# A change to a kernel

A Trainium2 kernel in raw Bass. Each change is traced through the code before it is run; then its result is given, and at the end why.

## The inputs

The reference program's inputs, by name, type and shape:

~~~text
L0_attn_x: float32 [4, 512, 128]
L0_attn_w_qkv: float32 [384, 128]
L0_attn_w_out: float32 [128, 128]
L0_attn_b_out: float32 [128]
L0_ffn_ln1_w: float32 [4, 128]
L0_ffn_ln2_w: float32 [4, 128]
L0_ffn_wq: float32 [4, 128, 1024]
L0_ffn_wk: float32 [4, 128, 256]
L0_ffn_wv: float32 [4, 128, 256]
L0_ffn_wo: float32 [4, 1024, 128]
L0_ffn_wr: float32 [4, 128, 8]
L0_ffn_wg: float32 [4, 8, 128, 256]
L0_ffn_wu: float32 [4, 8, 128, 256]
L0_ffn_wd: float32 [4, 8, 256, 128]
L1_attn_ln1_w: float32 [2, 128]
L1_attn_ln1_b: float32 [2, 128]
L1_attn_ln2_w: float32 [2, 128]
L1_attn_ln2_b: float32 [2, 128]
L1_attn_WQ: float32 [2, 8, 128, 16]
L1_attn_WK: float32 [2, 8, 128, 16]
L1_attn_WV: float32 [2, 8, 128, 16]
L1_attn_gn_w: float32 [2, 128]
L1_attn_gn_b: float32 [2, 128]
L1_attn_WG: float32 [2, 128, 128]
L1_attn_WO: float32 [2, 128, 128]
L1_attn_ffn_w1: float32 [2, 128, 512]
L1_attn_ffn_b1: float32 [2, 512]
L1_attn_ffn_w2: float32 [2, 512, 128]
L1_attn_ffn_b2: float32 [2, 128]
L1_ffn_W_A: float32 [8, 64, 128]
L1_ffn_W_B: float32 [8, 256, 64]
L1_ffn_W_up: float32 [8, 256, 128]
L1_ffn_W_down: float32 [8, 128, 256]
L2_attn_Wq: float32 [1024, 128]
L2_attn_Wk: float32 [1024, 128]
L2_attn_Wv: float32 [1024, 128]
L2_attn_Wo: float32 [128, 1024]
L2_attn_q_gamma: float32 [64]
L2_attn_q_beta: float32 [64]
L2_attn_k_gamma: float32 [64]
L2_attn_k_beta: float32 [64]
L2_ffn_Wq: float32 [128, 128]
L2_ffn_Wk: float32 [128, 128]
L2_ffn_Wv: float32 [128, 128]
L2_ffn_Wo: float32 [128, 128]
L2_ffn_bo: float32 [128]
L2_ffn_Wr: float32 [128, 8]
L2_ffn_We1: float32 [8, 128, 512]
L2_ffn_be1: float32 [8, 512]
L2_ffn_We2: float32 [8, 512, 128]
L2_ffn_be2: float32 [8, 128]
L2_ffn_ln1_g: float32 [128]
L2_ffn_ln1_b: float32 [128]
L2_ffn_ln2_g: float32 [128]
L2_ffn_ln2_b: float32 [128]
L3_attn_w_qkv: float32 [384, 128]
L3_attn_w_o: float32 [128, 128]
L3_ffn_weights: float32 [128, 128]
L3_ffn_scale: float32 [128]
L3_ffn_bias: float32 [128]
~~~

## The kernel

This version passes the check below. Parts that the changes do not touch are left out, as marked.

~~~python
import numpy as np
import concourse.bass as bass
from concourse import mybir
from contextlib import ExitStack, contextmanager, nullcontext
F32 = mybir.dt.float32
BF16 = mybir.dt.bfloat16
ACT = mybir.ActivationFunctionType
ALU = mybir.AluOpType
AX = mybir.AxisListType
B, S, D = 4, 512, 128
T = B * S
CH = 512
NC = T // CH
P = 128
# ... lines 15 to 18 left out
def stage(nc, names):
    with ExitStack() as held:
# ... lines 21 to 23 left out
        for sem in sems.values():
            nc.gpsimd.sem_clear(sem)
        nc.all_engine_barrier()
class Chain:
    def __init__(self, eng, sem, per_round=0, round_=0):
        self.eng, self.sem, self.n, self.base = eng, sem, 0, round_ * per_round
        self.per_round = per_round
    def add(self, ins):
        ins.then_inc(self.sem, 1)
        self.n += 1
        return self.n
    def wait(self, n=None):
        self.eng.wait_ge(self.sem, self.base + (self.n if n is None else n))
    def link(self, ins):
        self.add(ins)
        self.wait()
    def close(self):
        assert self.n == self.per_round, (self.n, self.per_round)
def load_columns(nc, pairs):
    with stage(nc, "loaded") as (block, s):
        @block.sync
        def _(sp):
            for out, src in pairs:
                sp.dma_start(out, src).then_inc(s["loaded"], 16)
            sp.wait_ge(s["loaded"], 16 * len(pairs))
def norm_stage(nc, m, src, dst, eps, rms=False, weight=None, bias=None, clip=None,
               residual=None, add=None):
    pre = clip or residual is not None or add is not None
    xc, sq, rstd = m.tmp1, m.tmp2, m.tmp3
    mean_bank, var_bank = (lambda c: m.psum[:, c, :]), (lambda c: m.psum[:, 4 + c, :])
    col = lambda t, c: t[:, c * CH:(c + 1) * CH]
    with stage(nc, "clipped mean_ready centred squared var_ready log_ready rstd_ready v_step") as (block, s):
        @block.tensor
        def _(pe):
            if not rms:
                for c in range(NC):
                    if pre:
                        pe.wait_ge(s["clipped"], c + 1)
                    nc.tensor.matmul(mean_bank(c), m.mean_w[:], col(src, c), start=True, stop=True)\
                        .then_inc(s["mean_ready"], 1)
            for c in range(NC):
                pe.wait_ge(s["squared"], c + 1)
                nc.tensor.matmul(var_bank(c), m.mean_w[:], col(sq, c), start=True, stop=True)\
                    .then_inc(s["var_ready"], 1)
        @block.scalar
        def _(act):
            for c in range(NC):
                if rms and clip:
                    act.wait_ge(s["clipped"], c + 1)
                elif not rms:
                    act.wait_ge(s["centred"], c + 1)
                nc.scalar.activation(col(sq, c), col(src if rms else xc, c), ACT.Square).then_inc(s["squared"], 1)
            for c in range(NC):
                act.wait_ge(s["var_ready"], c + 1)
                nc.scalar.activation(col(rstd, c), var_bank(c), ACT.Ln, bias=m.eps[eps]).then_inc(s["log_ready"], 1)
                act.wait_ge(s["log_ready"], c + 1)
                nc.scalar.activation(col(rstd, c), col(rstd, c), ACT.Exp, scale=-0.5).then_inc(s["rstd_ready"], 1)
        @block.vector
        def _(dve):
            step = Chain(dve, s["v_step"])
            if pre:
                for c in range(NC):
                    if clip:
                        last = nc.vector.tensor_scalar(col(src, c), col(src, c), clip, -clip, ALU.min, ALU.max)
                    if clip and residual is not None:
                        step.link(last)
                    if residual is not None:
                        last = nc.vector.tensor_tensor(col(src, c), col(src, c), col(residual, c), ALU.add)
                    if add is not None:
                        last = nc.vector.tensor_scalar(col(src, c), col(src, c), add, None, ALU.add)
                    last.then_inc(s["clipped"], 1)
            for c in range(NC):
                if not rms:
                    dve.wait_ge(s["mean_ready"], c + 1)
                    nc.vector.tensor_tensor(col(xc, c), col(src, c), mean_bank(c), ALU.subtract)\
# ... lines 99 to 103 left out
            for c in range(NC):
                dve.wait_ge(s["rstd_ready"], c + 1)
                if rms:
                    nc.vector.scalar_tensor_tensor(col(dst, c), col(src, c), weight, col(rstd, c), ALU.mult, ALU.mult)
                elif weight is None:
                    nc.vector.tensor_tensor(col(dst, c), col(xc, c), col(rstd, c), ALU.mult)
                else:
                    step.link(nc.vector.tensor_tensor(col(rstd, c), col(xc, c), col(rstd, c), ALU.mult))
                    nc.vector.tensor_scalar(col(dst, c), col(rstd, c), weight, bias, ALU.mult, ALU.add)
def linear_attention_stage(nc, m, a):
    H, HD = 16, 8
    NT = S // P
# ... lines 116 to 119 left out
    ke = m.tmp3[:, 0:CH].rearrange("p (t n) -> p t n", t=NT)
# ... lines 121 to 125 left out
    with stage(nc, "q_ps kv_ps q_min q_exp k_min k_exp q_done k_done v_step sums_ps sums_done "
                   "num_ps o_done y_ps y_done") as (block, s):
        @block.tensor
        def _(pe):
            for b in range(B):
# ... lines 131 to 136 left out
                for t in range(NT):
# ... lines 138 to 141 left out
                for t in range(NT):
                    nc.tensor.matmul(m.psum[:, 3, 0:128], kv[:, t, 0:128], kv[:, t, 128:256],
                                     start=t == 0, stop=t == NT - 1)
                for t in range(NT):
                    last = nc.tensor.matmul(m.psum[:, 4, 0:128], kv[:, t, 0:128], m.ones[:],
                                            start=t == 0, stop=t == NT - 1)
# ... lines 148 to 152 left out
                pe.wait_ge(s["o_done"], b + 1)
                nc.tensor.matmul(m.psum[:, 7, :], wo, o, start=True, stop=True).then_inc(s["y_ps"], 1)
        @block.scalar
        def _(act):
            for b in range(B):
                act.wait_ge(s["q_min"], b + 1)
                nc.scalar.activation(qe, qe, ACT.Exp).then_inc(s["q_exp"], 1)
                act.wait_ge(s["k_min"], b + 1)
                nc.scalar.activation(ke, ke, ACT.Exp).then_inc(s["k_exp"], 1)
        @block.vector
        def _(dve):
            step = Chain(dve, s["v_step"])
            kps = m.psum[:, 1:3, :].rearrange("p g (t n) -> p (g t) n", t=2)
            for b in range(B):
                dve.wait_ge(s["q_ps"], b + 1)
                if b:
                    dve.wait_ge(s["num_ps"], b)
                nc.vector.tensor_scalar(qe, m.psum[:, 0, :], 0.0, None, ALU.min).then_inc(s["q_min"], 1)
                dve.wait_ge(s["kv_ps"], b + 1)
                nc.vector.tensor_scalar(ke, kps[:, :, 0:128], 0.0, None, ALU.min).then_inc(s["k_min"], 1)
                nc.vector.tensor_copy(kv[:, 0:NT, 128:256], kps[:, :, 128:256])
                dve.wait_ge(s["q_exp"], b + 1)
                nc.vector.scalar_tensor_tensor(q, m.psum[:, 0, :], 0.0, qe, ALU.max, ALU.add).then_inc(s["q_done"], 1)
                dve.wait_ge(s["k_exp"], b + 1)
                nc.vector.scalar_tensor_tensor(kv[:, 0:NT, 0:128], kps[:, :, 0:128], 0.0, ke, ALU.max, ALU.add)\
                    .then_inc(s["k_done"], 1)
                dve.wait_ge(s["sums_ps"], b + 1)
                nc.vector.tensor_tensor(kvm, m.psum[:, 3, 0:128], m.block8[:], ALU.mult)
                nc.vector.tensor_tensor(ksm, m.psum[:, 4, 0:128], m.block8[:], ALU.mult).then_inc(s["sums_done"], 1)
                dve.wait_ge(s["num_ps"], b + 1)
                step.link(nc.vector.tensor_scalar(rden, m.psum[:, 5, :], 1e-6, None, ALU.add))
                step.link(nc.vector.reciprocal(rden, rden))
                if b:
                    dve.wait_ge(s["y_ps"], b)
                nc.vector.tensor_tensor(o, m.psum[:, 6, :], rden, ALU.mult).then_inc(s["o_done"], 1)
                dve.wait_ge(s["y_ps"], b + 1)
                nc.vector.scalar_tensor_tensor(m.s[:, b * CH:(b + 1) * CH], m.psum[:, 7, :], bo,
                                               m.x[:, b * CH:(b + 1) * CH], ALU.add, ALU.add)
class SoftmaxShape:
    def __init__(self, rows, stacks, causal, rope, q_scale, y_scale):
        self.rows, self.stacks, self.causal, self.rope = rows, stacks, causal, rope
        self.q_scale, self.y_scale = q_scale, y_scale
        self.per_stack = P // rows
        self.v_cols = rows if rope else P
        at = 0
        self.at = {}
        for name, width in (("k", P), ("kr", P * rope), ("q", P * stacks), ("qr", P * stacks * rope),
                            ("v", self.v_cols), ("wo", P * stacks)):
            self.at[name] = at
            at += width
        self.cols = at
GROUPS = 4
UNITS = 16
def softmax_attention_stage(nc, m, sh, weights, first_group):
    NT = S // P
    tiles = lambda u: (u % NT + 1) if sh.causal else NT
    head = lambda u: u // NT
    stack = lambda u: head(u) // sh.per_stack
    rows = lambda u: slice(head(u) % sh.per_stack * sh.rows, (head(u) % sh.per_stack + 1) * sh.rows)
# ... lines 212 to 219 stand in the diff
    kT = lambda slot: m.tmp1[:, slot * CH:(slot + 1) * CH]
    qT = lambda slot, k: m.tmp2[:, (2 * slot + k) * CH:(2 * slot + k + 1) * CH]
    v = lambda slot: m.tmp1[:, 1024 + slot * CH:1024 + slot * CH + NT * sh.v_cols].rearrange("p (t n) -> p t n", t=NT)
# ... lines 223 to 235 stand in the diff
                sp.dma_start(m.w[:, slot, 0:sh.cols], weights[bass.ds(first_group + g, 1)].rearrange("o p n -> p (o n)"))\
                    .then_inc(loaded[slot], 16)
                sp.dma_start(hb(slot), m.h[:, bass.ds(b * CH, CH)]).then_inc(loaded[slot], 16)
            for slot in range(2):
# ... lines 240 to 258 stand in the diff
                    last = nc.tensor.matmul(out[:, w - P:w], m.ident_bf[:], m.causal_bf[:], start=False, stop=True)
# ... lines 260 to 267 stand in the diff
                last.then_inc(s["t_ready"], 1)
            def values(n, u, slot):
                if u % per_stack_units == 0:
                    pe.wait_ge(s["o_done"], sh.stacks * n + stack(u) + 1)
                wait_pt(pe, n, u)
                c = slice(0, sh.rows) if sh.rope else rows(u)
                for t in range(tiles(u)):
                    last = nc.tensor.matmul(m.psum[rows(u), O_BANK, u % NT * P:(u % NT + 1) * P],
# ... lines 276 to 309 stand in the diff
                                                start=k == 0, stop=k == sh.stacks - 1)
# ... lines 311 to 388 stand in the diff
NE, NT_ALL = 8, T // P
def router_stage(nc, m, kind, weights, scratch):
    v3 = lambda k: m.big[:, k * 128:(k + 1) * 128].rearrange("p (t e) -> p t e", e=NE)
    lg, eq, cand, oh1, oh2, l2 = (v3(k) for k in range(6))
    comb = m.big[:, 768:896]
    col = lambda k: m.small[:, 64 + 16 * k:80 + 16 * k]
    m1, m2, first, d, w1, w2, z, p1, p2 = (col(k) for k in range(9))
    over_e = lambda c: c.rearrange("p (t o) -> p t o", o=1).to_broadcast([P, NT_ALL, NE])
    iota = m.iota8.rearrange("p (o e) -> p o e", o=1).to_broadcast([P, NT_ALL, NE])
    n_w = 512 if kind == "norm" else NE
    load_columns(nc, [(m.w[:, 0, 0:n_w], weights)])
    with stage(nc, "logits squared sums root top exps probs comb comb_t comb_s stored v_step a_step") as (block, s):
        @block.tensor
        def _(pe):
            for t in range(NT_ALL):
                out = m.psum[:, 0, t * NE:(t + 1) * NE]
                if kind == "norm":
                    out = m.psum[:, t % 4, :]
                    if t >= 4:
                        pe.wait_ge(s["squared"], t - 3)
                nc.tensor.matmul(out, m.h[:, t * P:(t + 1) * P], m.w[:, 0, 0:n_w], start=True, stop=True)\
                    .then_inc(s["logits"], 1)
            pe.wait_ge(s["comb"], 1)
            nc.tensor.transpose(m.psum[:, 4, 0:128], comb, m.ident[:]).then_inc(s["comb_t"], 1)
        @block.scalar
        def _(act):
            if kind == "norm":
                for t in range(NT_ALL):
                    act.wait_ge(s["logits"], t + 1)
                    if t >= 4:
                        act.wait_ge(s["sums"], t - 3)
                    nc.scalar.activation(m.tmp1[:, t % 4 * CH:t % 4 * CH + CH], m.psum[:, t % 4, :], ACT.Square)\
                        .then_inc(s["squared"], 1)
                act.wait_ge(s["sums"], NT_ALL)
                nc.scalar.activation(lg, lg, ACT.Sqrt).then_inc(s["root"], 1)
            act.wait_ge(s["top"], 1)
            if kind == "double":
                nc.scalar.activation(eq, eq, ACT.Exp)
            nc.scalar.activation(d, d, ACT.Exp).then_inc(s["exps"], 1)
            if kind == "double":
                act.wait_ge(s["probs"], 1)
                nc.scalar.activation(d, d, ACT.Exp).then_inc(s["exps"], 1)
        @block.vector
        def _(dve):
            link = Chain(dve, s["v_step"]).link
            if kind == "norm":
                for t in range(NT_ALL):
                    dve.wait_ge(s["squared"], t + 1)
                    sq = m.tmp1[:, t % 4 * CH:t % 4 * CH + CH].rearrange("p (e r) -> p e r", e=NE)
                    nc.vector.tensor_reduce(lg[:, t, :], sq, AX.X, ALU.add).then_inc(s["sums"], 1)
                dve.wait_ge(s["root"], 1)
            else:
                dve.wait_ge(s["logits"], NT_ALL)
                link(nc.vector.tensor_copy(lg, m.psum[:, 0, 0:128].rearrange("p (t e) -> p t e", e=NE)))
            def best(src, largest, onehot):
                link(nc.vector.tensor_reduce(largest, src, AX.X, ALU.max))
                link(nc.vector.tensor_tensor(eq, src, over_e(largest), ALU.is_ge))
                link(nc.vector.tensor_tensor(cand, eq, iota, ALU.mult))
                link(nc.vector.tensor_reduce(first, cand, AX.X, ALU.min))
                link(nc.vector.tensor_tensor(onehot, cand, over_e(first), ALU.is_equal))
            best(lg, m1, oh1)
            link(nc.vector.scalar_tensor_tensor(l2, oh1, -1e30, lg, ALU.mult, ALU.add))
            best(l2, m2, oh2)
            if kind == "double":
                link(nc.vector.tensor_tensor(eq, lg, over_e(m1), ALU.subtract))
            link(nc.vector.tensor_tensor(d, m2, m1, ALU.subtract))
            dve.sem_inc(s["top"], 1)
            dve.wait_ge(s["exps"], 1)
            if kind == "double":
                link(nc.vector.tensor_reduce(z, eq, AX.X, ALU.add))
                link(nc.vector.reciprocal(p1, z))
                link(nc.vector.tensor_tensor(p2, d, p1, ALU.mult))
                link(nc.vector.tensor_tensor(d, p2, p1, ALU.subtract))
                dve.sem_inc(s["probs"], 1)
                dve.wait_ge(s["exps"], 2)
            link(nc.vector.tensor_scalar(w1, d, 1.0, None, ALU.add))
            link(nc.vector.reciprocal(w1, w1))
            link(nc.vector.tensor_tensor(w2, d, w1, ALU.mult))
            link(nc.vector.tensor_tensor(oh1, oh1, over_e(w1), ALU.mult))
            link(nc.vector.tensor_tensor(oh2, oh2, over_e(w2), ALU.mult))
            nc.vector.tensor_tensor(comb.rearrange("p (e t) -> p t e", e=NE), oh1, oh2, ALU.add).then_inc(s["comb"], 1)
# ... lines 470 to 472 left out
        def _(sp):
            sp.wait_ge(s["comb_s"], 1)
            sp.dma_start(scratch.rearrange("e (t k) -> (e t) k", k=P), m.big[:, 896:1024]).then_inc(s["stored"], 16)
            sp.wait_ge(s["stored"], 16)
class ExpertShape:
    def __init__(self, kind):
        self.kind = kind
        self.tiles = {"gated": 2, "lowrank": 2, "gelu": 4, "ffn": 4}[kind]
        wide = self.tiles * P
# ... lines 482 to 485 left out
        for name, width in parts:
            self.at[name] = at
            at += width
        self.cols = at
def experts_stage(nc, m, sh, weights, first, scratch):
    FT, LAG = sh.tiles, 2
# ... lines 492 to 496 left out
    rounds = lambda eng: nullcontext(0) if single else eng.Fori(0, NE // 2)
    per_load = 16 if single else 32
    w = lambda slot, name, f=0, width=P: m.w[:, slot, sh.at[name] + f * P:sh.at[name] + f * P + width]
# ... lines 500 to 508 left out
    with stage(nc, "loaded0 loaded1 low_ps low_done gu_ps act_done h_done y_mm y_done acc_done") as (block, s):
        loaded = (s["loaded0"], s["loaded1"])
        @block.sync
        def _(sp):
            def load(e, slot):
                sp.dma_start(m.w[:, slot, 0:sh.cols], weights[bass.ds(first + e, 1)].rearrange("o p n -> p (o n)"))\
                    .then_inc(loaded[slot], 16)
                if single:
                    return
                sp.dma_start(m.gates[:, slot, :], scratch[bass.ds(e, 1)].to_broadcast([P, T])).then_inc(loaded[slot], 16)
# ... lines 519 to 522 left out
            with sp.Fori(0, NE // 2 - 1) as r:
                for slot in range(2):
                    sp.wait_ge(s["acc_done"], NC * (2 * r + slot + 1) + 1)
                    load(2 * r + 2 + slot, slot)
        @block.tensor
        def _(pe):
            with rounds(pe) as r:
                for slot in range(SLOTS):
                    e = 2 * r + slot
                    pe.wait_ge(loaded[slot], per_load * r + per_load)
                    def low_rank(c):
                        if c >= 2:
                            pe.wait_ge(s["low_done"], NC * e + c - 1)
                        nc.tensor.matmul(low_bank(c), w(slot, "a", width=64), h(c), start=True, stop=True)\
                            .then_inc(s["low_ps"], 1)
                    for k in range(U + LAG):
# ... lines 539 to 556 left out
                        if k >= 0:
                            c, f = k // FT, k % FT
                            if f == 0:
                                pe.wait_ge(s["y_done"], NC * e + max(c - 1, 0) + 1)
# ... lines 561 to 564 left out
        def _(act):
            with rounds(act) as r:
                for slot in range(SLOTS):
                    e = 2 * r + slot
                    for k in range(U):
                        act.wait_ge(s["gu_ps"], U * e + k + 1)
                        if gelu:
                            if k >= 3:
                                act.wait_ge(s["y_mm"], U * e + k - 2)
                            nc.scalar.activation(hidden(k), g_bank(k), ACT.Silu if single else ACT.Gelu, bias=w(slot, "b1")[:, k % FT:k % FT + 1])\
# ... lines 575 to 580 left out
        def _(dve):
            dve.sem_inc(s["y_done"], 1)
            dve.sem_inc(s["acc_done"], 1)
            with rounds(dve) as r:
                for slot in range(SLOTS):
# ... lines 586 to 591 left out
                    for k in range(U + LAG):
                        if low and k < U and k % FT == 0:
                            if k == 0:
                                low_copy(0)
                            elif k // FT >= 1:
                                low_copy(k // FT)
                        if k < U and not gelu:
# ... lines 599 to 601 left out
                            nc.vector.tensor_tensor(hidden(k), gate_act(k), u_bank(k), ALU.mult).then_inc(s["h_done"], 1)
                        j = k - LAG
                        if j >= 0 and j % FT == FT - 1:
# ... lines 605 to 611 left out
                            if single:
                                last = nc.vector.tensor_scalar(part(c), y_bank(c), w(slot, "b2", width=1), None, ALU.add)
                            elif gelu:
                                last = nc.vector.scalar_tensor_tensor(part(c), y_bank(c), w(slot, "b2", width=1), gate,
                                                                      ALU.add, ALU.mult)
                            else:
                                last = nc.vector.tensor_tensor(part(c), y_bank(c), gate, ALU.mult)
                            last.then_inc(s["y_done"], 1)
        @block.gpsimd
        def _(pool):
            with rounds(pool) as r:
                for slot in range(SLOTS):
                    e = 2 * r + slot
                    for c in range(NC):
                        pool.wait_ge(s["y_done"], NC * e + c + 2)
                        acc = m.x[:, c * CH:(c + 1) * CH]
                        nc.gpsimd.tensor_tensor(acc, acc, part(c), ALU.add).then_inc(s["acc_done"], 1)
# ... lines 629 to 637 left out
def causal_attention_stage(nc, m, sh, weights, first_group, decays=None):
    NT, HEADS, G, ret = S // P, sh.heads, sh.groups, sh.retention
    U = HEADS * NT
    width = lambda u: (NT - u % NT) * P
    rows = lambda u: slice(u // NT * sh.rows, (u // NT + 1) * sh.rows)
    BANKS, O_BANK, MEAN_BANK, VAR_BANK, W_BANK = 3, 3, 4, 5, 6
    NORMS = 1 if ret else 2
    PROJ = 3 if ret else 2
    V_STEPS = 4 if ret else 2
    steps = G * B
    per_load = 48 if ret else 32
    col = lambda slot, name: m.w[:, slot, sh.at[name]:sh.at[name] + P]
    hb = lambda slot: m.hb[:, slot, :]
    part = lambda t, i: t[:, i * CH:(i + 1) * CH]
    qT, kT = (lambda slot: part(m.tmp1, slot)), (lambda slot: part(m.tmp1, 2 + slot))
    v = lambda slot: part(m.tmp2, slot).rearrange("p (t n) -> p t n", t=NT)
    oT, gate = part(m.tmp2, 2), part(m.tmp2, 3)
    sT = lambda u: m.p[:, u % 3, 0:width(u)]
    sq, rstd = part(m.tmp3, 0), part(m.tmp3, 1)
    xpos = lambda i: part(m.tmp4, i)
    table = lambda slot, u: (m.gates[:, slot, u // NT * CH:u // NT * CH + width(u)] if ret
                             else m.tri[:, 0:width(u)])
    block_mean = m.block16 if ret else m.block64
    with stage(nc, "loaded0 loaded1 proj_ps proj_done raw_ready mean_ps centred squared var_ps log_ready rstd_ready "
                   "normed s_ready s_done pv_done o_done gate_ps gate_done y_ready y_done v_step") as (block, s):
        loaded = (s["loaded0"], s["loaded1"])
        @block.sync
        def _(sp):
            def load(g, b, slot):
                sp.dma_start(m.w[:, slot, 0:sh.cols], weights[bass.ds(first_group + g, 1)].rearrange("o p n -> p (o n)"))\
                    .then_inc(loaded[slot], 16)
                sp.dma_start(hb(slot), m.h[:, bass.ds(b * CH, CH)]).then_inc(loaded[slot], 16)
                if ret:
                    sp.dma_start(m.gates[:, slot, :], decays[bass.ds(g, 1)].rearrange("o p n -> p (o n)"))\
                        .then_inc(loaded[slot], 16)
            for slot in range(2):
                load(0, slot, slot)
            with sp.Fori(0, G) as g:
                for slot in range(2):
                    sp.wait_ge(s["y_ready"], 4 * g + slot + 1)
                    load(g, 2 + slot, slot)
                for slot in range(2):
                    sp.wait_ge(s["y_ready"], 4 * g + slot + 3)
                    load(g + 1, slot, slot)
            for slot in range(2):
                sp.wait_ge(loaded[slot], per_load * (2 * G + 1))
        @block.tensor
        def _(pe):
# ... lines 686 to 690 left out
            with pe.Fori(0, steps // 2) as r:
                for slot in range(2):
                    n = 2 * r + slot
                    pe.wait_ge(loaded[slot], per_load * r + per_load)
                    pe.wait_ge(s["y_done"], n + 1)
                    pairs = [("q", "qr"), ("k", "kr")] if ret else [("q", "k")]
                    for i, names in enumerate(pairs):
                        if i:
                            pe.wait_ge(s["proj_done"], PROJ * n + i)
                        for j, name in enumerate(names):
                            last = nc.tensor.matmul(m.psum[:, W_BANK + j, :], col(slot, name), hb(slot),
                                                    start=True, stop=True)
                        last.then_inc(s["proj_ps"], 1)
                    pe.wait_ge(s["proj_done"], PROJ * n + PROJ - 1)
                    for t in range(NT):
                        last = nc.tensor.matmul(m.psum[:, W_BANK, t * P:(t + 1) * P], hb(slot)[:, t * P:(t + 1) * P],
                                                col(slot, "v"), start=True, stop=True)
                    last.then_inc(s["proj_ps"], 1)
                    if ret:
                        nc.tensor.matmul(m.psum[:, W_BANK + 1, :], col(slot, "wg"), hb(slot), start=True, stop=True)\
                            .then_inc(s["gate_ps"], 1)
                    else:
                        for i, x in enumerate((qT(slot), kT(slot))):
                            norm(n, i, x, x)
                        pe.wait_ge(s["normed"], NORMS * n + NORMS)
                    pe.wait_ge(s["proj_done"], PROJ * n + PROJ)
                    pe.wait_ge(s["o_done"], n + 1)
                    for u in range(U + 2):
                        if u < U:
                            if u >= BANKS:
                                pe.wait_ge(s["s_done"], U * n + u - BANKS + 1)
                            t = u % NT
                            nc.tensor.matmul(m.psum[:, u % BANKS, 0:width(u)], kT(slot)[rows(u), t * P:(t + 1) * P],
                                             qT(slot)[rows(u), t * P:CH], start=True, stop=True).then_inc(s["s_ready"], 1)
                        w = u - 2
                        if w >= 0:
                            t = w % NT
                            pe.wait_ge(s["s_done"], U * n + w + 1)
                            nc.tensor.matmul(m.psum[rows(w), O_BANK, t * P:CH], v(slot)[:, t, rows(w)], sT(w),
                                             start=t == 0, stop=t == NT - 1).then_inc(s["pv_done"], 1)
                    if ret:
                        norm(n, 0, oT, oT)
                        pe.wait_ge(s["normed"], n + 1)
                    pe.wait_ge(s["o_done"], n + 2)
                    nc.tensor.matmul(m.psum[:, W_BANK, :], col(slot, "wo"), oT, start=True, stop=True)\
                        .then_inc(s["y_ready"], 1)
        @block.scalar
        def _(act):
            with act.Fori(0, steps // 2) as r:
                for slot in range(2):
                    n = 2 * r + slot
                    if ret:
                        act.wait_ge(s["gate_ps"], n + 1)
                        nc.scalar.activation(gate, m.psum[:, W_BANK + 1, :], ACT.Silu).then_inc(s["gate_done"], 1)
                    for i in range(NORMS):
                        x = oT if ret else (qT(slot), kT(slot))[i]
# ... lines 747 to 749 left out
                        nc.scalar.activation(rstd, m.psum[:, VAR_BANK, :], ACT.Ln, bias=m.eps5).then_inc(s["log_ready"], 1)
                        act.wait_ge(s["log_ready"], NORMS * n + i + 1)
                        nc.scalar.activation(rstd, rstd, ACT.Exp, scale=-0.5).then_inc(s["rstd_ready"], 1)
                        act.wait_ge(s["normed"], NORMS * n + i + 1)
        @block.vector
        def _(dve):
            def step(r, slot, b):
                n = 2 * r + slot
                chain = Chain(dve, s["v_step"], V_STEPS, n)
                w0, w1 = m.psum[:, W_BANK, :], m.psum[:, W_BANK + 1, :]
                def norm(i, x, weight, bias):
# ... lines 761 to 763 left out
                    chain.link(nc.vector.tensor_tensor(x, x, rstd, ALU.mult))
                    last = nc.vector.tensor_scalar(x, x, weight, bias, ALU.mult, ALU.add)
                    if ret:
                        chain.link(last)
                        last = nc.vector.tensor_tensor(x, x, gate, ALU.mult)
                    last.then_inc(s["normed"], 1)
                dve.wait_ge(s["proj_ps"], PROJ * n + 1)
                if ret:
                    for i, out in enumerate((qT(slot), kT(slot))):
                        dve.wait_ge(s["proj_ps"], PROJ * n + i + 1)
                        nc.vector.tensor_tensor(out, w0, xpos(2 * i), ALU.mult)
                        chain.link(nc.vector.tensor_tensor(m.rot[:], w1, xpos(2 * i + 1), ALU.mult))
                        nc.vector.tensor_tensor(out, out, m.rot[:], ALU.add).then_inc(s["proj_done"], 1)
                else:
                    nc.vector.tensor_copy(qT(slot), w0).then_inc(s["raw_ready"], 1)
                    nc.vector.tensor_copy(kT(slot), w1).then_inc(s["raw_ready"], 1)
                    dve.wait_ge(s["raw_ready"], NORMS * n + 2)
                    dve.sem_inc(s["proj_done"], 1)
                dve.wait_ge(s["proj_ps"], PROJ * n + PROJ)
                nc.vector.tensor_copy(v(slot), w0.rearrange("p (t n) -> p t n", t=NT)).then_inc(s["proj_done"], 1)
                if not ret:
                    for i, x in enumerate((qT(slot), kT(slot))):
                        norm(i, x, m.cols[:, 8 + 2 * i:9 + 2 * i], m.cols[:, 9 + 2 * i:10 + 2 * i])
                for u in range(U):
                    dve.wait_ge(s["s_ready"], U * n + u + 1)
                    if u >= 3:
                        dve.wait_ge(s["pv_done"], U * n + u - 2)
                    nc.vector.tensor_tensor(sT(u), m.psum[:, u % BANKS, 0:width(u)], table(slot, u), ALU.mult)\
                        .then_inc(s["s_done"], 1)
                dve.wait_ge(s["pv_done"], U * n + U)
                o_copied = nc.vector.tensor_copy(oT, m.psum[:, O_BANK, :])
                o_copied.then_inc(s["o_done"], 1)
                if ret:
                    dve.wait_ge(s["o_done"], n + 2)
                    dve.sem_inc(s["raw_ready"], 1)
                    dve.wait_ge(s["gate_done"], n + 1)
                    norm(0, oT, m.w[:, slot, 7 * P:7 * P + 1], m.w[:, slot, 7 * P + 1:7 * P + 2])
                dve.wait_ge(s["y_ready"], n + 1)
                xb = m.x[:, bass.ds(b * CH, CH)]
                nc.vector.tensor_tensor(xb, w0, xb, ALU.add).then_inc(s["y_done"], 1)
                dve.wait_ge(s["y_done"], n + 2)
                chain.close()
            dve.sem_inc(s["o_done"], 1)
            dve.sem_inc(s["y_done"], 1)
# ... lines 808 to 810 left out
def sign_projection_stage(nc, m, a):
# ... lines 812 to 815 left out
    with stage(nc, "signs y_ps v_step") as (block, s):
# ... lines 817 to 822 left out
        def _(dve):
            link = Chain(dve, s["v_step"]).link
            link(nc.vector.tensor_scalar(w, w, 0.0, 2.0, ALU.is_ge, ALU.mult))
            link(nc.vector.tensor_scalar(w, w, -1.0, None, ALU.add))
            dve.sem_inc(s["signs"], 1)
            for c in range(NC):
                dve.wait_ge(s["y_ps"], c + 1)
                link(nc.vector.tensor_scalar(y(c), m.psum[:, c, :], m.cols[:, 0:1], m.cols[:, 1:2], ALU.mult, ALU.add))
                link(nc.vector.tensor_scalar(y(c), y(c), 100.0, -100.0, ALU.min, ALU.max))
                nc.vector.tensor_tensor(m.s[:, c * CH:(c + 1) * CH], x(c), y(c), ALU.add)
def build(nc, a, first=1, stages=99):
    with ExitStack() as held:
# ... lines 835 to 841 left out
        m.hb = sb("hb", [P, 2, CH])
        m.p = sb("p", [P, 3, CH])
        m.gates = sb("gates", [P, 2, T])
        m.rot = sb("rot", [P, CH])
# ... lines 846 to 851 left out
        m.psum = held.enter_context(nc.psum_tensor("psum", [P, 8, CH], F32))
# ... lines 853 to 867 left out
        if first <= 2 <= stages:
            sh = SoftmaxShape(64, 2, True, True, 1.0, 1.0)
            load_columns(nc, [(m.s[:], m.x[:])])
            with nc.Fori(0, L0_LAYERS) as layer:
# ... lines 872 to 875 left out
                softmax_attention_stage(nc, m, sh, a["l0f_attn"], layer * GROUPS)
# ... lines 877 to 881 left out
        if first <= 3 <= stages:
            load_columns(nc, [(m.s[:], m.x[:])])
            with nc.Fori(0, L1_LAYERS) as layer:
                load_columns(nc, [(m.cols[:, 0:4], flat(a["l1a_ln"], layer))])
                norm_stage(nc, m, m.x, m.h, 1e-5, weight=m.cols[:, 0:1], bias=m.cols[:, 1:2])
# ... lines 887 to 918 left out
        with stage(nc, "stored") as (block, s):
            @block.sync
            def _(sp):
                sp.dma_start(a["out"], m.x[:]).then_inc(s["stored"], 16)
                sp.wait_ge(s["stored"], 16)
# ... lines 924 to 1033 left out
    return np.stack([np.asarray(v).reshape(P) for v in vectors], 1)
# ... lines 1035 to 1059 left out
~~~

## The check

Each version is built for the chip and then run in the instruction-level simulator with its race detector on. The run must end, and the outputs must be finite and agree with the reference within bounds. A version can fail by a data race, a semaphore race, a deadlock, NaN or inf, wrong values, a read of memory that it has not written, or a refusal by the build. The simulator fills memory that was never written with NaN and refuses most reads of bytes that still belong to an earlier tile.

## Change 1, to the kernel above

~~~diff
--- before.py
+++ after.py
@@ -212,8 +212,10 @@
     per_stack_units = sh.per_stack * NT
     PROJ = sh.stacks + 2
     V_STEPS = (1 + sh.stacks) * (1 if sh.rope else 0)
-    S_BANKS, T_BANK, O_BANK, W_BANK = 3, 3, 5, 6
+    T_BANK, O_BANK, W_BANK = 3, 5, 6
     steps = GROUPS * B
+    FREE = 4
+    PROJ_AT = [5, 8, 11, 14][:PROJ]
     def col(slot, name, k=0, width=P):
         return m.w[:, slot, sh.at[name] + k * P:sh.at[name] + k * P + width]
     hb = lambda slot: m.hb[:, slot, :]
@@ -223,13 +225,18 @@
     ropes = lambda i: m.tmp3[:, i * CH:(i + 1) * CH]
     oT = lambda k: m.tmp4[:, k * CH:(k + 1) * CH]
     pT = lambda u: m.tmp4[:, 1024 + u % 2 * CH:1024 + u % 2 * CH + tiles(u) * P]
-    p = lambda u: m.p[:, u % 3, 0:tiles(u) * P]
+    bank = lambda u: u % 3 if u < UNITS - 1 else 1
+    s_before = lambda u: next(d for d in range(1, UNITS) if bank((u - d) % UNITS) == bank(u))
+    scores_ps = lambda u: m.psum[:, bank(u), 0:tiles(u) * P]
+    p = lambda u: m.p[:, bank(u), 0:tiles(u) * P]
     neg_max, row_sum, row_inv = m.small[:, 0:16], m.small[:, 16:32], m.small[:, 32:48]
     with stage(nc, "loaded0 loaded1 proj_ps proj_done s_ready max_ready exp_done inv_ready p_ready t_ready "
                    "pt_by_act pt_by_dve pv_done o_done y_ready y_done v_step") as (block, s):
         loaded = (s["loaded0"], s["loaded1"])
+        def unit_of(n, j):
+            return (n, j) if j < UNITS else (n + 1, j - UNITS)
         def wait_pt(eng, n, u):
-            eng.wait_ge((s["pt_by_act"], s["pt_by_dve"])[u % 2], n * (UNITS // 2) + u // 2 + 1)
+            eng.wait_ge((s["pt_by_act"], s["pt_by_dve"])[u % 2], n * (UNITS // 2) + u // 2 + 1 + FREE)
         @block.sync
         def _(sp):
             def load(g, b, slot):
@@ -240,19 +247,38 @@
                 load(0, slot, slot)
             with sp.Fori(0, GROUPS) as g:
                 for slot in range(2):
-                    sp.wait_ge(s["y_ready"], 4 * g + slot + 1)
+                    sp.wait_ge(s["y_ready"], 4 * g + slot + 1 + 1)
                     load(g, 2 + slot, slot)
                 for slot in range(2):
-                    sp.wait_ge(s["y_ready"], 4 * g + slot + 3)
+                    sp.wait_ge(s["y_ready"], 4 * g + slot + 3 + 1)
                     load(g + 1, slot, slot)
-            sp.wait_ge(s["loaded0"], 32 * (2 * GROUPS + 1))
-            sp.wait_ge(s["loaded1"], 32 * (2 * GROUPS + 1))
+            for slot in range(2):
+                sp.wait_ge(loaded[slot], 32 * (2 * GROUPS + 1))
         @block.tensor
         def _(pe):
+            def project(n, r, slot, k):
+                if k == 0:
+                    pe.wait_ge(loaded[slot], 32 * r + 32)
+                    pe.wait_ge(s["y_done"], n + 1)
+                else:
+                    pe.wait_ge(s["proj_done"], PROJ * n + k)
+                if k == PROJ - 1:
+                    for t in range(NT):
+                        last = nc.tensor.matmul(m.psum[:, W_BANK, t * sh.v_cols:(t + 1) * sh.v_cols],
+                                                hb(slot)[:, t * P:(t + 1) * P],
+                                                col(slot, "v", width=sh.v_cols), start=True, stop=True)
+                else:
+                    a, b = ("k", 0) if k == 0 else ("q", k - 1)
+                    last = nc.tensor.matmul(m.psum[:, W_BANK, :], col(slot, a, b), hb(slot), start=True, stop=True)
+                    if sh.rope:
+                        last = nc.tensor.matmul(m.psum[:, W_BANK + 1, :], col(slot, a + "r", b), hb(slot),
+                                                start=True, stop=True)
+                last.then_inc(s["proj_ps"], 1)
             def scores(n, u, slot):
-                if u >= S_BANKS:
-                    pe.wait_ge(s["exp_done"], UNITS * n + u - S_BANKS + 1)
-                out, w = m.psum[:, u % S_BANKS, 0:tiles(u) * P], tiles(u) * P
+                if u == 0:
+                    pe.wait_ge(s["proj_done"], PROJ * n + PROJ)
+                pe.wait_ge(s["exp_done"], UNITS * n + u - s_before(u) + 1 + FREE)
+                out, w = scores_ps(u), tiles(u) * P
                 last = nc.tensor.matmul(out, qT(slot, stack(u))[rows(u), u % NT * P:(u % NT + 1) * P],
                                         kT(slot)[rows(u), 0:w], start=True, stop=not sh.causal)
                 if sh.causal:
@@ -260,8 +286,7 @@
                 last.then_inc(s["s_ready"], 1)
             def transposes(n, u):
                 pe.wait_ge(s["p_ready"], UNITS * n + u + 1)
-                if u >= 2:
-                    wait_pt(pe, n, u - 2)
+                pe.wait_ge((s["pt_by_act"], s["pt_by_dve"])[u % 2], n * (UNITS // 2) + u // 2 + FREE)
                 for t in range(tiles(u)):
                     last = nc.tensor.transpose(m.psum[:, T_BANK + u % 2, t * P:(t + 1) * P],
                                                p(u)[:, t * P:(t + 1) * P], m.ident[:])
@@ -276,34 +301,21 @@
                                             v(slot)[:, t, c], pT(u)[:, t * P:(t + 1) * P],
                                             start=t == 0, stop=t == tiles(u) - 1)
                 last.then_inc(s["pv_done"], 1)
+            for k in range(PROJ):
+                project(0, 0, 0, k)
+            for j in range(3):
+                scores(0, j, 0)
+            transposes(0, 0)
             with pe.Fori(0, steps // 2) as r:
                 for slot in range(2):
                     n = 2 * r + slot
-                    pe.wait_ge(loaded[slot], 32 * r + 32)
-                    pe.wait_ge(s["y_done"], n + 1)
-                    for k in range(PROJ):
-                        if k:
-                            pe.wait_ge(s["proj_done"], PROJ * n + k)
-                        if k == PROJ - 1:
-                            for t in range(NT):
-                                last = nc.tensor.matmul(m.psum[:, W_BANK, t * sh.v_cols:(t + 1) * sh.v_cols],
-                                                        hb(slot)[:, t * P:(t + 1) * P],
-                                                        col(slot, "v", width=sh.v_cols), start=True, stop=True)
-                        else:
-                            a, b = ("k", 0) if k == 0 else ("q", k - 1)
-                            last = nc.tensor.matmul(m.psum[:, W_BANK, :], col(slot, a, b), hb(slot), start=True, stop=True)
-                            if sh.rope:
-                                last = nc.tensor.matmul(m.psum[:, W_BANK + 1, :], col(slot, a + "r", b), hb(slot),
-                                                        start=True, stop=True)
-                        last.then_inc(s["proj_ps"], 1)
-                    pe.wait_ge(s["proj_done"], PROJ * n + PROJ)
-                    for u in range(UNITS + 3):
-                        if u < UNITS:
-                            scores(n, u, slot)
-                        if 2 <= u < UNITS + 2:
-                            transposes(n, u - 2)
-                        if 3 <= u:
-                            values(n, u - 3, slot)
+                    for j in range(3, UNITS + 3):
+                        n_j, u = unit_of(n, j)
+                        scores(n_j, u, slot if j < UNITS else 1 - slot)
+                        transposes(*unit_of(n, j - 2))
+                        values(n, j - 3, slot)
+                        if j in PROJ_AT:
+                            project(n + 1, r + slot, 1 - slot, PROJ_AT.index(j))
                     for k in range(sh.stacks):
                         pe.wait_ge(s["o_done"], sh.stacks * n + k + 2)
                         last = nc.tensor.matmul(m.psum[:, W_BANK, :], col(slot, "wo", k), oT(k),
@@ -311,78 +323,100 @@
                     last.then_inc(s["y_ready"], 1)
         @block.scalar
         def _(act):
+            def exponential(n, u):
+                act.wait_ge(s["max_ready"], UNITS * n + u + 1)
+                act.wait_ge(s["t_ready"], UNITS * n + u - s_before(u) + 1 + FREE)
+                nc.scalar.activation(p(u), scores_ps(u), ACT.Exp,
+                                     bias=neg_max[:, u:u + 1], accum_out=row_sum[:, u:u + 1])\
+                    .then_inc(s["exp_done"], 1)
+            def evacuate(n, u):
+                act.wait_ge(s["t_ready"], UNITS * n + u + 1 + FREE)
+                act.wait_ge(s["pv_done"], UNITS * n + u - 1 + FREE)
+                nc.scalar.copy(pT(u), m.psum[:, T_BANK + u % 2, 0:tiles(u) * P]).then_inc(s["pt_by_act"], 1)
+            act.sem_inc(s["exp_done"], FREE)
+            act.sem_inc(s["pt_by_act"], FREE)
+            for j in range(3):
+                exponential(0, j)
+            evacuate(0, 0)
             with act.Fori(0, steps // 2) as r:
                 for slot in range(2):
                     n = 2 * r + slot
-                    for u in range(UNITS + 2):
-                        if u < UNITS:
-                            act.wait_ge(s["max_ready"], UNITS * n + u + 1)
-                            if u >= 3:
-                                act.wait_ge(s["t_ready"], UNITS * n + u - 2)
-                            nc.scalar.activation(p(u), m.psum[:, u % S_BANKS, 0:tiles(u) * P], ACT.Exp,
-                                                 bias=neg_max[:, u:u + 1], accum_out=row_sum[:, u:u + 1])\
-                                .then_inc(s["exp_done"], 1)
-                        w = u - 2
-                        if w >= 0 and w % 2 == 0:
-                            act.wait_ge(s["t_ready"], UNITS * n + w + 1)
-                            if w >= 2:
-                                act.wait_ge(s["pv_done"], UNITS * n + w - 1)
-                            nc.scalar.copy(pT(w), m.psum[:, T_BANK + w % 2, 0:tiles(w) * P]).then_inc(s["pt_by_act"], 1)
+                    for j in range(3, UNITS + 3):
+                        exponential(*unit_of(n, j))
+                        if j % 2 == 0:
+                            evacuate(*unit_of(n, j - 2))
         @block.gpsimd
         def _(pool):
+            def normalise(n, u):
+                pool.wait_ge(s["inv_ready"], UNITS * n + u + 1)
+                nc.gpsimd.tensor_tensor(p(u), p(u), row_inv[:, u:u + 1].to_broadcast([P, tiles(u) * P]), ALU.mult)\
+                    .then_inc(s["p_ready"], 1)
+            for j in range(2):
+                normalise(0, j)
             with pool.Fori(0, steps // 2) as r:
                 for slot in range(2):
-                    n = 2 * r + slot
-                    for u in range(UNITS):
-                        pool.wait_ge(s["inv_ready"], UNITS * n + u + 1)
-                        nc.gpsimd.tensor_tensor(p(u), p(u), row_inv[:, u:u + 1].to_broadcast([P, tiles(u) * P]), ALU.mult)\
-                            .then_inc(s["p_ready"], 1)
+                    for j in range(2, UNITS + 2):
+                        normalise(*unit_of(2 * r + slot, j))
         @block.vector
         def _(dve):
+            w0, w1 = m.psum[:, W_BANK, :], m.psum[:, W_BANK + 1, :]
+            def projected(n, slot, k, chain):
+                dve.wait_ge(s["proj_ps"], PROJ * n + k + 1)
+                if k == PROJ - 1:
+                    last = nc.vector.tensor_copy(v(slot), w0[:, 0:NT * sh.v_cols].rearrange("p (t n) -> p t n", t=NT))
+                elif sh.rope:
+                    out, tab = (kT(slot), 0) if k == 0 else (qT(slot, k - 1), 2)
+                    nc.vector.tensor_tensor(out, w0, ropes(tab), ALU.mult)
+                    chain.link(nc.vector.tensor_tensor(m.rot[:], w1, ropes(tab + 1), ALU.mult))
+                    last = nc.vector.tensor_tensor(out, out, m.rot[:], ALU.add)
+                elif k == 0:
+                    last = nc.vector.tensor_copy(kT(slot), w0)
+                else:
+                    last = nc.vector.tensor_scalar(qT(slot, k - 1), w0, sh.q_scale, None, ALU.mult)
+                last.then_inc(s["proj_done"], 1)
+            def maximum(n, u):
+                dve.wait_ge(s["s_ready"], UNITS * n + u + 1)
+                nc.vector.tensor_reduce(neg_max[:, u:u + 1], scores_ps(u), AX.X, ALU.max, negate=True)\
+                    .then_inc(s["max_ready"], 1)
+            def inverse(n, u):
+                dve.wait_ge(s["exp_done"], UNITS * n + u + 1 + FREE)
+                nc.vector.reciprocal(row_inv[:, u:u + 1], row_sum[:, u:u + 1]).then_inc(s["inv_ready"], 1)
+            def evacuate(n, u):
+                dve.wait_ge(s["t_ready"], UNITS * n + u + 1 + FREE)
+                dve.wait_ge(s["pv_done"], UNITS * n + u - 1 + FREE)
+                nc.vector.tensor_copy(pT(u), m.psum[:, T_BANK + u % 2, 0:tiles(u) * P]).then_inc(s["pt_by_dve"], 1)
             def step(r, slot, b):
                 n = 2 * r + slot
-                chain = Chain(dve, s["v_step"], V_STEPS, n)
-                w0, w1 = m.psum[:, W_BANK, :], m.psum[:, W_BANK + 1, :]
-                for k in range(PROJ):
-                    dve.wait_ge(s["proj_ps"], PROJ * n + k + 1)
-                    if k == PROJ - 1:
-                        last = nc.vector.tensor_copy(v(slot), w0[:, 0:NT * sh.v_cols].rearrange("p (t n) -> p t n", t=NT))
-                    elif sh.rope:
-                        out, tab = (kT(slot), 0) if k == 0 else (qT(slot, k - 1), 2)
-                        nc.vector.tensor_tensor(out, w0, ropes(tab), ALU.mult)
-                        chain.link(nc.vector.tensor_tensor(m.rot[:], w1, ropes(tab + 1), ALU.mult))
-                        last = nc.vector.tensor_tensor(out, out, m.rot[:], ALU.add)
-                    elif k == 0:
-                        last = nc.vector.tensor_copy(kT(slot), w0)
-                    else:
-                        last = nc.vector.tensor_scalar(qT(slot, k - 1), w0, sh.q_scale, None, ALU.mult)
-                    last.then_inc(s["proj_done"], 1)
-                for u in range(UNITS + 4):
-                    if u < UNITS:
-                        dve.wait_ge(s["s_ready"], UNITS * n + u + 1)
-                        nc.vector.tensor_reduce(neg_max[:, u:u + 1], m.psum[:, u % S_BANKS, 0:tiles(u) * P], AX.X,
-                                                ALU.max, negate=True).then_inc(s["max_ready"], 1)
-                    if 1 <= u <= UNITS:
-                        dve.wait_ge(s["exp_done"], UNITS * n + u)
-                        nc.vector.reciprocal(row_inv[:, u - 1:u], row_sum[:, u - 1:u]).then_inc(s["inv_ready"], 1)
-                    w = u - 2
-                    if 0 <= w < UNITS and w % 2 == 1:
-                        dve.wait_ge(s["t_ready"], UNITS * n + w + 1)
-                        if w >= 2:
-                            dve.wait_ge(s["pv_done"], UNITS * n + w - 1)
-                        nc.vector.tensor_copy(pT(w), m.psum[:, T_BANK + w % 2, 0:tiles(w) * P]).then_inc(s["pt_by_dve"], 1)
-                    w = u - 4
-                    if w >= 0 and (w + 1) % per_stack_units == 0 or u == UNITS + 3:
-                        w = min(w, UNITS - 1)
-                        dve.wait_ge(s["pv_done"], UNITS * n + w + 1)
-                        nc.vector.tensor_copy(oT(stack(w)), m.psum[:, O_BANK, :]).then_inc(s["o_done"], 1)
-                dve.wait_ge(s["y_ready"], n + 1)
+                chain = Chain(dve, s["v_step"], V_STEPS, n + 1)
+                for j in range(3, UNITS + 3):
+                    maximum(*unit_of(n, j))
+                    inverse(*unit_of(n, j - 1))
+                    if j % 2 == 1:
+                        evacuate(*unit_of(n, j - 2))
+                    if j - 1 in PROJ_AT:
+                        projected(n + 1, 1 - slot, PROJ_AT.index(j - 1), chain)
+                    if (j - 3) % per_stack_units == 0 and j > 3 or j == UNITS + 2:
+                        u = j - 4 if j < UNITS + 2 else UNITS - 1
+                        dve.wait_ge(s["pv_done"], UNITS * n + u + 1 + FREE)
+                        if stack(u) == 0:
+                            dve.wait_ge(s["y_ready"], n + 1)
+                        nc.vector.tensor_copy(oT(stack(u)), m.psum[:, O_BANK, :]).then_inc(s["o_done"], 1)
+                dve.wait_ge(s["y_ready"], n + 1 + 1)
                 xb = m.x[:, bass.ds(b * CH, CH)]
                 nc.vector.scalar_tensor_tensor(xb, w0, sh.y_scale, xb, ALU.mult, ALU.add).then_inc(s["y_done"], 1)
                 dve.wait_ge(s["y_done"], n + 2)
                 chain.close()
-            dve.sem_inc(s["o_done"], 1)
-            dve.sem_inc(s["y_done"], 1)
+            for name, credit in (("o_done", 1), ("y_done", 1), ("y_ready", 1), ("t_ready", FREE), ("pv_done", FREE),
+                                 ("pt_by_dve", FREE)):
+                dve.sem_inc(s[name], credit)
+            chain = Chain(dve, s["v_step"], V_STEPS)
+            for k in range(PROJ):
+                projected(0, 0, k, chain)
+            chain.close()
+            for j in range(3):
+                maximum(0, j)
+                if j:
+                    inverse(0, j - 1)
             with dve.Fori(0, GROUPS) as g:
                 for b in range(B):
                     step(2 * g + b // 2, b % 2, b)
~~~

### Trace

1. The hunks in order.
- Constants: `S_BANKS` goes; `FREE = 4` and `PROJ_AT` (5, 8, 11, 14 cut to PROJ entries) come in.
- Names: `bank(u)`, `s_before(u)`, `scores_ps`, and `p(u)` indexed by `bank(u)` over PSUM banks 0 to 2 and `m.p` slots 0 to 2. `unit_of` carries j into the next step, and `wait_pt` gains FREE.
- SP: the `y_ready` thresholds gain 1; the final waits become a loop.
- PE: `project` becomes a helper on banks 6 and 7 using `loaded`, `y_done`, `proj_done` and `proj_ps`. `scores` waits on shifted `exp_done`. `transposes` waits on shifted `pt_by_*`. A prologue is added, and the loop runs j = 3 to 18 with `project(n + 1, ...)` inside.
- ACT: helpers, credits on `exp_done` and `pt_by_act`, a prologue, loop j = 3 to 18.
- Pool: `normalise` helper, prologue of two units, loop j = 2 to 17.
- DVE: helpers, credits on six semaphores, a prologue, and `step` with interleaved projections. `oT` copies gain a `y_ready` wait.

2. Score banks: does `s_before` name the right previous user? Banks are 0,1,2,...,0 (u=12), 1 (13), 2 (14), 1 (15).
- u=0: d=4 (unit 12). u=1: d=2 (unit 15). u=2: d=4 (unit 14). u=3: d=3. u=15: d=2 (unit 13).
- Waits on `exp_done` in step 0 are 0-4+1+4=1, 4, 3, then 5 for u=3. The ACT credit gives 4 at once, and exponential(0,0) gives 5. u=15 waits for 18, which is unit 13's count (4+14).
- Step 1, u=0 waits for 17, which is unit 12. The arithmetic holds in the first, last and wrapped trips.

3. Does the short distance of 2 at u=15 lock the engines? Scores 15 needs exponential 13. That needs `max_ready` 13 and `t_ready` of unit 10, whose transposes are at j=12 on PE. Exponential 15 needs `t_ready` of 13, which PE issues at j=15 right after scores 15. Transposes 13 needs `p_ready` 13, from inverse 13 at DVE j=14. No loop appears here.

4. Prologue order.
- DVE issues its credits, then projected 0 to 3, then maximum 0, maximum 1, inverse 0, maximum 2, inverse 1.
- PE runs project 0 to 3 with `y_done` >= 1 (the credit), `loaded[0]` >= 32 and `proj_done` >= 1, 2, 3. Then come scores 0, 1, 2 with `proj_done` >= 4 at u=0, and transposes(0,0) with `p_ready` >= 1 and `pt_by_act` >= 4.
- ACT runs exponentials 0, 1, 2 with `t_ready` >= 1, 4, 3, all within the credit of 4, then evacuate(0,0) with `t_ready` >= 5 and `pv_done` >= 3.
- Pool normalises units 0 and 1. Each of these is met, so the prologue finishes.

5. Can two increments meet one wait? `t_ready`, `pv_done` and `y_ready` are raised by both DVE (credit) and PE. PE's first `t_ready` increment follows `p_ready`, which follows DVE maxima issued after all the credits. The first `pv_done` and `y_ready` increments come later still. `exp_done` and `pt_by_act` are raised by ACT alone, `pt_by_dve`, `o_done` and `y_done` by DVE alone. The credits are ordered ahead of PE's increments.

6. The `v_step` chain: `V_STEPS` is 3 for two stacks with rope. Projected k=0, 1, 2 link once each, so both the prologue and each step close at 3. A step's base is (n+1)*3, following the prologue's 3. Without rope both counts are 0. The assertion holds.

7. First loop trips on PE, n=0, slot 0.
- j=3: scores(0,3) waits `exp_done` >= 5; transposes(0,1) waits `p_ready` >= 2 and `pt_by_dve` >= 4; values(0,0) waits `o_done` >= 1 and `pt_by_act` >= 5. All are reachable.
- j=4: scores 4 waits for 6; transposes 2 needs `p_ready` 3, from inverse 2 at DVE j=3 and Pool j=2; values 1 needs `pt_by_dve` >= 5, from DVE evacuate(0,1) at j=3. That waits for `t_ready` >= 6, which transposes(0,1) gives. Reachable.
- j=5: scores 5, transposes 3 and values 2 proceed likewise. Then `if j in PROJ_AT:` is true and `project(n + 1, r + slot, 1 - slot, 0)` becomes project(1, 0, 1, 0).

8. What does project(1, 0, 1, 0) wait for? `pe.wait_ge(loaded[slot], 32 * r + 32)` is `loaded1` >= 32, which the initial `load(0, 1, 1)` gives. Next, `pe.wait_ge(s["y_done"], n + 1)` has the helper's n = 1, so it needs `y_done` >= 2.
- `y_done` sources: the DVE credit `("y_done", 1)` and `.then_inc(s["y_done"], 1)` at the end of `step`. The value before step 0 ends is 1, and the line `dve.wait_ge(s["y_done"], n + 2)` confirms that step 0 raises it to 2.
- That increment stands behind `dve.wait_ge(s["y_ready"], n + 1 + 1)`, which needs 2. The credit is 1, and the second comes from PE's `last.then_inc(s["y_ready"], 1)` after the j loop of step 0.
- PE has not left j=5, so it cannot issue that matmul.

9. Could anything else release PE? DVE, continuing alone, does j=3, 4, 5 and then at j=6 waits in `maximum` for `s_ready` >= 7, which PE's scores(0,6) would give. So DVE stops well before its `y_done` increment. The engines' queues are in order for such waits; the Trainium skill's TensorE page limits reordering to pulling LDWEIGHTS ahead, with matmuls in program order. No later PE matmul can pass the wait. The wait cycle is closed: PE on `y_done` 2, DVE on `s_ready` 7, and then `y_ready` 2.

10. Remaining places, briefly.
- SP waits `y_ready` >= 2 for the first reload of slot 0; it would be met only after step 0, so it stalls as well.
- Last-trip loads: project(16) needs `loaded0` >= 32*8+32 = 288, equal to the 9 loads of slot 0.
- Overwriting `kT(1 - slot)` at j=6 comes after step n-1's scores have ended on PE, ordered through `proj_ps`.
- `oT(0)` is guarded by `y_ready` >= n+1, met by the credit at n=0.
- No unordered access appears among the accesses before j=5. Exponential 3 rewrites `p` slot 0 only after `t_ready` >= 5, which is transposes(0,0). Evacuate waits on `pv_done` before reusing `pT`.

11. Weighing. The `y_done` threshold is relative to the step being projected, while the projection now sits inside the preceding step. It therefore asks for the output of the very step PE is in. This holds for every schedule, on the first loop round of the first softmax attention stage, and nothing earlier was found to fail. The forecast is a deadlock.

Verdict before the run: it deadlocks (chance of passing: 3 in 100).

### Result

The version deadlocked.

~~~text
DeadlockException: Deadlock detected!
simulate(): machine quiescent with 15 timeline(s) still parked — deadlock:
  Core 0: DVE waits for PE, PE waits for DVE.
  The program has branches, so an instruction said to be still to come may never run.
  Core 0: DVE is stuck at I-1817 (TensorReduce, kernel.py:379): s_ready (Sem141) is 6 and must be >= 7. PE I-739 (Matmult, kernel.py:285) adds 1 on each pass of its loop, and PE is stuck in that loop at I-824; 34 more instructions would add to it.
  Core 0: PE is stuck at I-824 (Matmult, kernel.py:272): y_done (Sem152) is 1 and must be >= 2. DVE I-1743 (EventSemaphore) adds 1 on each pass of its loop, and DVE is stuck in that loop at I-1817; 4 more instructions would add to it.
  Core 0: PL is stuck at I-1617 (TensorTensor, kernel.py:352): inv_ready (Sem144) is 5 and must be >= 6. DVE I-1770 (Reciprocal, kernel.py:383) adds 1 on each pass of its loop, and DVE is stuck in that loop at I-1817; 65 more instructions would add to it.
  Core 0: ACT is stuck at I-1375 (RegisterAlu, just before kernel.py:329): max_ready (Sem142) is 6 and must be >= 7. DVE I-1766 (TensorReduce, kernel.py:379) adds 1 on
~~~

## Trying a fix

Steps 8 and 9 found this fault: I-824 is `project(1, 0, 1, 0)` with `y_done` 1 against 2, and I-1817 is maximum 6 with `s_ready` 6 against 7. Projecting one step ahead needs one more `y_done` credit, with DVE's own closing wait raised to match.

~~~diff
--- before.py
+++ after.py
@@ -405,7 +405,7 @@
                 xb = m.x[:, bass.ds(b * CH, CH)]
                 nc.vector.scalar_tensor_tensor(xb, w0, sh.y_scale, xb, ALU.mult, ALU.add).then_inc(s["y_done"], 1)
-                dve.wait_ge(s["y_done"], n + 2)
+                dve.wait_ge(s["y_done"], n + 3)
                 chain.close()
-            for name, credit in (("o_done", 1), ("y_done", 1), ("y_ready", 1), ("t_ready", FREE), ("pv_done", FREE),
+            for name, credit in (("o_done", 1), ("y_done", 2), ("y_ready", 1), ("t_ready", FREE), ("pv_done", FREE),
                                  ("pt_by_dve", FREE)):
                 dve.sem_inc(s[name], credit)
~~~

With a credit of 2, the projection for step n + 1 waits for the output read of step n - 1, the last reader of bank 6 before it. The final projection needs 17, which is 2 plus 15 finished steps, and DVE's closing wait still counts its own increment. The prologue wait still counts a credit. The risk is a hidden fault in the later interleaving or in the discarded last projection; the other counts appear to close. Chance of passing: 84 in 100.

The patched version passed the check.

The run confirms that the cycle is gone and that the wrap into the next step and the last projection finish; the patched version was not run on a chip. The patch cures the fault and gives up no overlap. Moving the wait out of `project`, to just before the call inside PE's j loop, with the loop's own n + 1, would also serve. That form was not run, and the two changed lines of the patch were tested only together.

## Why change 1 failed

The rule comes from the code's counts: this threshold has to leave out the step in which PE still stands, because that step raises `y_done` only after matmuls that PE issues behind the wait. In the passing kernel the projections of step n opened step n, so n + 1 meant the credit plus n finished steps.

The larger credit keeps that wait's purpose: bank 6 is not overwritten before DVE has read the previous output. In the prologue the wait is met by the credit alone, since no output of the stage precedes it.

A chip would hang too: the wait is unsatisfiable, and the Trainium skill's debugging page ("Debugging Trainium Hangs") lists that as a cause of hangs (not run).

The trace in hindsight. Steps 8 and 9 decided it, and they hold. Recounted: the `s_before` distances 4, 2, 4, 3 and 2, the `exp_done` thresholds 1, 4, 3, 5, 18 and 17, the chain's 3 links, and the 288 of the last load. The first result settles that the prologue completes and that PE reaches j = 5. The later wrap of units into the next step, and the last load, were not reached in that run; the patched version keeps those lines and passed.

To carry over. When work for step n + 1 is hoisted into step n, recompute each wait threshold in the moved helper: a count meaning "all earlier steps done" now includes the step still running, and closes a cycle if its increment depends on work that the waiting engine issues after the wait.
